# A change to a kernel

A Trainium2 kernel in raw Bass. Each change is traced through the code before it is run; then its result is given, and at the end why.

## The inputs

From the reference program:

~~~python
kernel_name = 'mk_hybrid_d2_jaxref_r8_9a4760'
~~~

The reference program's inputs, by name, type and shape:

~~~text
L0_attn_a_x: float32 [2, 512, 512]
L0_attn_a_Wq_d: float32 [512, 12]
L0_attn_a_bq_d: float32 [12]
L0_attn_a_W_qk: float32 [12, 128]
L0_attn_a_b_qk: float32 [128]
L0_attn_a_Wkv_d: float32 [512, 4]
L0_attn_a_bkv_d: float32 [4]
L0_attn_a_Wv_u: float32 [4, 512]
L0_attn_a_bv_u: float32 [512]
L0_attn_a_Wo: float32 [512, 512]
L0_attn_a_bo: float32 [512]
L0_attn_b_Wq: float32 [4096, 512]
L0_attn_b_Wkr: float32 [512, 512]
L0_attn_b_Wdk: float32 [512, 512]
L0_attn_b_Wupk: float32 [512, 512]
L0_attn_b_Wupv: float32 [1024, 512]
L0_attn_b_Wo: float32 [512, 4096]
L0_ffn_weight: float32 [512, 512]
L0_ffn_bias: float32 [512]
L0_ffn_lora_A: float32 [3, 16, 512]
L0_ffn_lora_B: float32 [3, 512, 16]
L0_ffn_lora_start_indices: int32 [4]
L1_attn_a_wq_a: float32 [192, 512]
L1_attn_a_q_norm_w: float32 [192]
L1_attn_a_wq_b: float32 [6144, 192]
L1_attn_a_wkv_a: float32 [128, 512]
L1_attn_a_kv_norm_w: float32 [64]
L1_attn_a_wkv_b: float32 [8192, 64]
L1_attn_a_wo: float32 [512, 4096]
L1_attn_b_qkv_w: float32 [512, 1536]
L1_attn_b_qkv_b: float32 [1536]
L1_attn_b_out_w: float32 [512, 512]
L1_attn_b_out_b: float32 [512]
L1_ffn_W_base: float32 [512, 512]
L1_ffn_b_base: float32 [512]
L1_ffn_W_router: float32 [8, 512]
L1_ffn_A: float32 [8, 16, 512]
L1_ffn_B: float32 [8, 512, 16]
~~~

## The kernel

This version passes the check below. Parts that the changes do not touch are left out, as marked.

~~~python
from contextlib import ExitStack
import numpy as np
import concourse.bass as bass
from concourse import mybir
F32 = mybir.dt.float32
F32R = mybir.dt.float32r
BF16 = mybir.dt.bfloat16
I32 = mybir.dt.int32
U16 = mybir.dt.uint16
U32 = mybir.dt.uint32
ALU = mybir.AluOpType
ACT = mybir.ActivationFunctionType
AX = mybir.AxisListType
P = 128
BATCH, SEQ, DIM = 2, 512, 512
TILES = BATCH * SEQ // P
QT = SEQ // P
KT = DIM // P
HEADS = 32
# ... lines 20 to 497 left out
def ffn1_chain(nc, m, d, prefix, project=False):
# ... lines 499 to 501 left out
    HALF = TILES // 2
# ... lines 503 to 505 left out
    with ExitStack() as ctx:
# ... lines 507 to 544 left out
        half = lambda x, q: x[:, HALF * q:HALF * (q + 1)]
# ... lines 546 to 568 left out
        def _(act):
# ... lines 570 to 586 left out
            def odds(q):
                act.wait_ge(s_gap, q + 1)
                act.activation(half(ratio, q), half(gap, q), ACT.Exp).then_inc(s_ratio, 1)
            def weighted_hi(q):
                act.wait_ge(s_turned, q + 1)
                act.activation(half(weightedT_hi, q), turned[:, :, :], ACT.Copy).then_inc(s_thi, 1)
# ... lines 593 to 653 left out
        def _(dve):
# ... lines 655 to 683 left out
            def choose(q):
                tiles = range(HALF * q, HALF * (q + 1))
                logit = half(routed, q)[:, :, ER:NA]
                numbers = expert_no[:, :].unsqueeze(1).broadcast_to([P, HALF, EXPERTS])
                by_expert = lambda x: half(x, q).broadcast_to([P, HALF, EXPERTS])
# ... lines 689 to 695 left out
                note(dve.tensor_copy(half(at1f, q), half(at1, q)[:, :, 0:1]))
                settle()
                note(dve.tensor_tensor(half(hot1, q), numbers, by_expert(at1f), ALU.is_equal))
                settle()
                note(dve.scalar_tensor_tensor(half(rest, q), half(hot1, q), -3.0e38, logit, ALU.mult, ALU.add))
# ... lines 701 to 704 left out
                dve.tensor_tensor(half(gap, q), half(top2, q)[:, :, 0:1], half(top1, q)[:, :, 0:1],
# ... lines 706 to 709 left out
                note(dve.tensor_copy(half(at2f, q), half(at2, q)[:, :, 0:1]))
                settle()
                note(dve.tensor_tensor(half(hot2, q), numbers, by_expert(at2f), ALU.is_equal))
            def share(q):
                tiles = range(HALF * q, HALF * (q + 1))
                by_expert = lambda x: half(x, q).broadcast_to([P, HALF, EXPERTS])
                dve.wait_ge(s_ratio, q + 1)
                note(dve.tensor_scalar(half(denom, q), half(ratio, q), 1.0, None, ALU.add))
                settle()
                note(dve.reciprocal(half(share1, q), half(denom, q)))
                settle()
                note(dve.tensor_tensor(half(share2, q), half(share1, q), half(ratio, q), ALU.mult))
                note(dve.tensor_tensor(half(hot1, q), half(hot1, q), by_expert(share1), ALU.mult))
                settle()
                note(dve.tensor_tensor(half(hot2, q), half(hot2, q), by_expert(share2), ALU.mult))
                settle()
                note(dve.tensor_tensor(half(combine, q), half(hot1, q), half(hot2, q), ALU.add))
# ... lines 727 to 732 left out
            def weighted_lo(q):
                dve.wait_ge(s_thi, q + 1)
                dve.tensor_tensor(half(weightedT_lo, q), turned[:, :, :], half(weightedT_hi, q).bitcast(F32),
# ... lines 736 to 818 left out
        def _(pe):
# ... lines 820 to 856 left out
            def base(t):
                if t >= 3:
                    pe.wait_ge(s_x, t - 2)
                for k in range(KT):
                    if t == 0:
                        pe.wait_ge(s_wlo, k + 1)
                    mm3(pe, y[t % 3][:, :], pair(xT_hi, xT_lo, slice(None), t, k), pair(w_hi, w_lo, slice(None), k),
# ... lines 864 to 872 left out
            def experts(t):
# ... lines 874 to 879 left out
                mm3(pe, y[t % 3][:, :], pair(weightedT_hi, weightedT_lo, slice(None), t), (wb_hi[:, :], wb_lo[:, :]),
# ... lines 881 to 927 left out
class Units:
    def __init__(self, n, per_turn, fills, together, vdim, causal=True, sum_in_v=False,
                 probs=None, o_sb=None, probsT_odd=None, score_banks=2):
# ... lines 931 to 938 left out
        if sum_in_v:
            self.recip = n.sb("recip", [P, BATCH, QT, together])
            self.o_sb = n.sb("o_sb", [P, BATCH, QT, P]) if o_sb is None else o_sb
# ... lines 942 to 944 left out
        if together == 1:
            self.probsT = n.sb("probsT", [P, 4, QT, P])
        else:
            shape = [P, QT, together, QT, P]
            self.probsT = [n.sb("probsT", shape), n.sb("probsT_odd", shape) if probsT_odd is None else probsT_odd]
# ... lines 950 to 953 left out
        self.s_pv, self.s_fill, self.s_hi, self.s_lo = [n.sem(k) for k in ("pv", "fill", "outhi", "outlo")]
    def pe_start(self, pe):
        for s in (self.s_scores, self.s_turned, self.s_pv, self.s_fill):
# ... lines 957 to 987 left out
    def times_v(self, pe, i, u, qt, fill, v_of):
        pe.wait_ge(self.s_copied[u % 2], done(i * (self.per_turn // 2) + u // 2))
        if qt == 0:
            pe.wait_ge(self.s_lo, done(i * self.fills + fill - len(self.out)))
        for k in range(self.keys(qt)):
            last = pe.matmul(self.out[fill % len(self.out)][:, qt, :], v_of(k), self.probsT[:, u % 4, k, :], start=k == 0,
                             stop=k == self.keys(qt) - 1)
        last.then_inc(self.s_fill if qt == QT - 1 else self.s_pv, 1)
# ... lines 996 to 998 left out
    def times_v_together(self, pe, i, h, fill, v_of):
        self.wait_probs(pe, i, h)
        pe.wait_ge(self.s_lo, done(i * self.fills + fill - len(self.out)))
        for k in range(QT):
            first = k if self.causal else 0
            for e in range(self.together):
                last = pe.matmul(self.out[fill % len(self.out)][e * self.vdim:(e + 1) * self.vdim, first:QT, :].rearrange(
                    "v t q -> v (t q)"), v_of(e, k), self.probsT[h % 2][:, k, e, first:QT, :].rearrange(
                    "p t q -> p (t q)"), start=k == 0, stop=k == QT - 1)
        last.then_inc(self.s_fill, 1)
    def back_to_tokens(self, pe, m, i, b, fill):
        pe.wait_ge(self.s_lo, done(i * self.fills + fill - 1))
        for qt in range(QT):
            last = pe.transpose(self.out[fill % len(self.out)][:, qt, :], self.o_sb[:, b, qt, :], m.ident[:, :])
# ... lines 1013 to 1033 left out
    def slot(self, u, qt):
        if self.together == 1:
            return self.probsT[:, u % 4, 0:self.keys(qt), :]
        return self.probsT[u // self.per_batch % 2][:, 0:self.keys(qt), u % self.together, qt, :]
# ... lines 1038 to 1043 left out
    def output(self, dve, i, b, fill):
        dve.wait_ge(self.s_fill, done(i * self.fills + fill))
        dve.tensor_copy(self.o_sb[:, b, :, :], self.out[fill % len(self.out)][:, :, :]).then_inc(self.s_lo, 1)
# ... lines 1047 to 1065 left out
class TwoPassUnits(Units):
    def __init__(self, n, fills, together, vdim, probsT_odd):
# ... lines 1068 to 1074 left out
        self.o_sb = n.sb("o_sb", [P, BATCH, QT, P])
        self.shifted = n.sb("shifted", [P, BATCH, QT, P], F32R)
        self.probsT = [n.sb("probsT", [P, QT, together, QT, P]), probsT_odd]
# ... lines 1078 to 1088 left out
    def of(self, i, b, u):
        return i * (BATCH * QT * self.together) + (b * (QT * self.together) + u)
    def score(self, pe, i, b, u, queries, keys):
        pe.wait_ge(self.s_max, done(self.of(i, b, u - 2)))
        pe.matmul(self.by_query[u % 2][:, :], queries, keys, start=True, stop=True).then_inc(self.s_scores, 1)
    def transpose_maxima(self, pe, m, i, b):
        pe.wait_ge(self.s_max, done(self.of(i, b, QT * self.together - 1)))
# ... lines 1096 to 1099 left out
    def score_by_key(self, pe, i, b, u, keys, rows):
        if u == 0:
            pe.wait_ge(self.s_shifted, done(i * BATCH + b))
        pe.wait_ge(self.s_exp, done(self.of(i, b, u - 2)))
        pe.matmul(self.by_key[u % 2][:, :], keys, self.shifted[rows, b, :, :].rearrange("p t q -> p (t q)"),
                  start=True, stop=True).then_inc(self.s_by_key, 1)
    def wait_probs(self, pe, i, b):
        pe.wait_ge(self.s_exp, done(self.of(i, b, QT * self.together - 1)))
    def maximum(self, dve, i, b, u, column):
        dve.wait_ge(self.s_scores, done(self.of(i, b, u)))
# ... lines 1110 to 1116 left out
    def exponential(self, act, i, b, u, fill):
        act.wait_ge(self.s_by_key, done(self.of(i, b, u)))
        act.wait_ge(self.s_fill, done(i * self.fills + fill - self.fills))
        act.activation(self.probsT[b][:, u // self.together, u % self.together, :, :].rearrange("p t q -> p (t q)"),
                       self.by_key[u % 2][:, :], ACT.Exp).then_inc(self.s_exp, 1)
def attn0a_block(nc, m, d, prefix):
    QLAT, KVLAT, HD = 12, 4, 16
    ROWS = 3 * KVLAT
    MAX_ROW, GROUP = ROWS, 32
    G, TURNS = 4, HEADS // 4
    STEPS = TURNS * BATCH
# ... lines 1128 to 1130 left out
    for step in range(STEPS + 1):
        if step >= 1:
            fills.append(("M", step - 1))
        if step + 1 < STEPS:
# ... lines 1135 to 1137 left out
    fills.append(("T", STEPS - 1))
    FILL = {f: at + 1 for at, f in enumerate(fills)}
    with ExitStack() as ctx:
# ... lines 1141 to 1158 left out
        values = n.sb("values", [P, TILES, HEADS, 2 * HD])
        negmax = n.sb("negmax", [P, 2, QT, P])
        recip = n.sb("recip", [P, 2, QT, G])
        o_sb = n.sb("o_sb", [P, 2, QT, P])
        probsT = [n.sb("probsT", [P, QT, G, QT, P]), m.probsT_odd]
# ... lines 1164 to 1170 left out
        s_aux, s_qpart, s_q, s_shifted = [n.sem(k) for k in ("aux", "qpart", "q", "shifted")]
        s_by_query, s_max, s_by_key, s_exp = [n.sem(k) for k in ("by_query", "max", "by_key", "exp")]
        s_pv, s_osb, s_recip, s_out = [n.sem(k) for k in ("pv", "osb", "recip", "tokens")]
        block = ctx.enter_context(nc.Block())
        LOADS = 6
        aux_flat = aux[:, :, :].rearrange("p t q -> p (t q)")
        @block.sync
        def _(sp):
            for dst, name in ((down[:, :, :], "a0_down"), (down_bias[:, :], "a0_down_bias"), (wqk[:, :], "a0_wqk"),
                              (wv[32:32 + KVLAT, :], "a0_wv"), (row_kind[:, :], "a0_row_kind")):
                src = d[name].rearrange("(k p) o -> p k o", p=P) if name == "a0_down" else d[name]
                sp.dma_start(dst, src).then_inc(s_load, 16)
            sp.dma_start(bv[:, :], d["a0_bv"].partition_broadcast(P)).then_inc(s_load, 16)
            sp.dma_start(out_bias[:, :], d["a0_bo"].partition_broadcast(P)).then_inc(s_out_bias, 16)
            sp.wait_ge(s_lo, 4)
            sp.wait_ge(s_lat, 4)
            m.prefetch(sp, 1, m.pre[1][:, :].rearrange("p (k o) -> p k o", k=KT),
                       d["ffn0_w"].rearrange("(k p) o -> p k o", p=P))
            sp.wait_ge(s_hi, 5)
            sp.wait_ge(s_kmix, 1)
            m.prefetch(sp, 0, m.pre[0][:, :].rearrange("p (k o) -> p k o", k=KT),
                       d["a0_wo"].rearrange("(k p) o -> p k o", p=P))
        @block.gpsimd
        def _(pool):
            pool.memset(negmax[:, :, :, :], 0.0).then_inc(s_ones, 1)
            pool.memset(values[:, :, :, HD:2 * HD], 0.0).then_inc(s_ones, 1)
            pool.wait_ge(s_ones, 2)
            pool.memset(values[:, :, :, HD:HD + 1], 1.0).then_inc(s_ones, 1)
            pool.wait_ge(s_out_bias, 16)
            for t in range(TILES):
                pool.tensor_tensor(m.x[:, t, :], m.x[:, t, :], out_bias[:, :], ALU.add).then_inc(s_biased, 1)
        @block.scalar
        def _(act):
            act.wait_ge(s_load, 16 * LOADS)
            act.activation(down_hi[:, :, :], down[:, :, :], ACT.Copy).then_inc(s_hi, 1)
            act.activation(wqk_hi[:, :], wqk[:, :], ACT.Copy).then_inc(s_hi, 1)
            act.activation(wv_hi[32:32 + KVLAT, :], wv[32:32 + KVLAT, :], ACT.Copy).then_inc(s_hi, 1)
            for g in range(4):
                act.wait_ge(s_lat, g + 1)
                act.activation(lat[:, g // 2, bass.ts(g % 2, SEQ)], proj[g % 2], ACT.Identity,
                               bias=down_bias[:, g // 2:g // 2 + 1]).then_inc(s_latev, 1)
            act.wait_ge(s_latev, 4)
            act.activation(lat_hi[:, :], lat[:, 1, :], ACT.Copy).then_inc(s_hi, 1)
            act.activation(key_part[:, :], lat[:, 0, :], ACT.Copy, scale=row_kind[:, 0:1]).then_inc(s_hi, 1)
            def signed_queries(step):
                act.wait_ge(s_aux, FILL["Q", step])
                if step >= 2:
                    act.wait_ge(s_q, step - 1)
                act.activation(query_part[:, step % 2, :], aux_flat, ACT.Copy, scale=row_kind[:, 2:3])\
                    .then_inc(s_qpart, 1)
            def exponential(step, u):
# ... lines 1222 to 1235 stand in the diff
                    if g == 0 and step >= 2:
                        exponential(step - 2, NU - 2)
                        exponential(step - 2, NU - 1)
# ... lines 1239 to 1246 stand in the diff
        def _(dve):
            for g, (lo, full, hi) in enumerate(((down_lo[:, :, :], down[:, :, :], down_hi[:, :, :]),
                                                (wqk_lo[:, :], wqk[:, :], wqk_hi[:, :]),
                                                (wv_lo[32:32 + KVLAT, :], wv[32:32 + KVLAT, :],
                                                 wv_hi[32:32 + KVLAT, :]))):
                dve.wait_ge(s_hi, g + 1)
                dve.tensor_tensor(lo, full, hi.bitcast(F32), ALU.subtract).then_inc(s_lo, 1)
            dve.wait_ge(s_hi, 4)
            dve.tensor_tensor(lat_lo[:, :], lat[:, 1, :], lat_hi[:, :].bitcast(F32), ALU.subtract).then_inc(s_lo, 1)
            dve.wait_ge(s_hi, 5)
            dve.scalar_tensor_tensor(keys[:, :], lat[:, 0, :], row_kind[:, 1:2], key_part[:, :].bitcast(F32),
                                     ALU.mult, ALU.add).then_inc(s_kmix, 1)
            for t in range(TILES):
                dve.wait_ge(s_vps, t + 1)
                dve.tensor_tensor(values[:, t, :, 0:HD], proj[t % 2].rearrange("p (h x) -> p h x", x=HD),
                                  bv[:, :].rearrange("p (h x) -> p h x", x=HD), ALU.add).then_inc(s_v, 1)
            def mix_queries(step):
                dve.wait_ge(s_qpart, step + 1)
                dve.scalar_tensor_tensor(queries[:, step % 2, :], aux_flat, row_kind[:, 3:4],
                                         query_part[:, step % 2, :].bitcast(F32), ALU.mult,
                                         ALU.add).then_inc(s_q, 1)
            def maximum(step, g):
                qt, a = divmod(g, 2)
                dve.wait_ge(s_by_query, NG * step + g + 1)
                if g == 0 and step >= 2:
                    dve.wait_ge(s_aux, FILL["M", step - 2])
                into = negmax[:, step % 2, qt, :].rearrange("p (j x) -> p j x", j=G)[:, 2 * a:2 * a + 2, MAX_ROW]
                dve.tensor_reduce(into, by_query[g % 2][:, :, :], AX.X, ALU.max, negate=True).then_inc(s_max, 1)
            def shift(step):
                dve.wait_ge(s_aux, FILL["M", step])
                if step >= 2:
                    dve.wait_ge(s_by_key, NU * (step - 1))
                dve.tensor_tensor(shifted[:, step % 2, :], aux_flat, queries[:, step % 2, :].bitcast(F32),
                                  ALU.add).then_inc(s_shifted, 1)
            def to_tokens(step):
                turn, b = divmod(step, BATCH)
                dve.wait_ge(s_aux, FILL["T", step])
                x = aux[:, :, :].rearrange("p t (g x) -> p t g x", g=G)
                dve.reciprocal(recip[:, step % 2, :, :], x[:, :, :, HD]).then_inc(s_recip, 1)
                dve.wait_ge(s_recip, step + 1)
                dve.tensor_tensor(m.tok[:, b * QT:(b + 1) * QT, bass.ts(turn, G * HD)].rearrange(
                    "p t (g x) -> p t g x", g=G), x[:, :, :, 0:HD],
                    recip[:, step % 2, :, :].unsqueeze(3).broadcast_to([P, QT, G, HD]), ALU.mult).then_inc(s_out, 1)
            mix_queries(0)
            dve.wait_ge(s_ones, 3)
            for step in range(STEPS + 2):
                for g in range(NG):
                    if step < STEPS:
                        maximum(step, g)
                    if g == 0 and 1 <= step <= STEPS:
                        shift(step - 1)
                    if g == 3 and step + 1 < STEPS:
# ... lines 1299 to 1302 left out
        def _(pe):
            pe.wait_ge(s_lo, 1)
            for g in range(4):
                if g >= 2:
                    pe.wait_ge(s_latev, g - 1)
                for k in range(KT):
                    last = mm3(pe, proj[g % 2], pair(down_hi, down_lo, slice(None), k, bass.ts(g // 2, P)),
                               pair(m.xnT_hi, m.xnT_lo, slice(None), k, bass.ts(g % 2, SEQ)),
                               start=k == 0, stop=k == KT - 1)
                last.then_inc(s_lat, 1)
            pe.wait_ge(s_lo, 4)
            pe.wait_ge(s_latev, 4)
            for t in range(TILES):
                if t >= 2:
                    pe.wait_ge(s_v, t - 1)
                mm3(pe, proj[t % 2], pair(lat_hi, lat_lo, slice(32, 32 + KVLAT), bass.ts(t, P)),
                    pair(wv_hi, wv_lo, slice(32, 32 + KVLAT)), start=True, stop=True).then_inc(s_vps, 1)
            def aux_free(fill):
                at = FILL[fill] - 2
                if at >= 0:
                    kind, step = fills[at]
                    pe.wait_ge({"Q": s_q, "M": s_shifted, "T": s_out}[kind], step + 1)
            def project_queries(step):
                turn, b = divmod(step, BATCH)
                aux_free(("Q", step))
                mm3(pe, aux_flat, pair(wqk_hi, wqk_lo, slice(None), bass.ts(turn, P)),
                    pair(lat_hi, lat_lo, slice(0, QLAT + 1), bass.ts(b, SEQ)), start=True, stop=True).then_inc(s_aux, 1)
            def turn_maxima(step):
                pe.wait_ge(s_max, NG * (step + 1))
                aux_free(("M", step))
                for qt in range(QT):
                    last = pe.transpose(aux[:, qt, :], negmax[:, step % 2, qt, :], m.ident[:, :])
                last.then_inc(s_aux, 1)
            def scores(step, g):
                qt, a = divmod(g, 2)
                b = step % BATCH
                if NG * step + g >= 2:
                    pe.wait_ge(s_max, NG * step + g - 1)
                if g == 0:
                    pe.wait_ge(s_q, step + 1)
                for e in range(2):
                    rows = slice(GROUP * (2 * a + e), GROUP * (2 * a + e + 1))
                    last = pe.matmul(by_query[g % 2][:, e, :], queries[rows, step % 2, bass.ts(qt, P)],
                                     keys[rows, bass.ts(b, SEQ)], start=True, stop=True)
                last.then_inc(s_by_query, 1)
            def scores_by_key(step, u):
                kt, j = divmod(u, G)
                b = step % BATCH
                if NU * step + u >= 2:
                    pe.wait_ge(s_exp, NU * step + u - 1)
                if u == 0:
                    pe.wait_ge(s_shifted, step + 1)
# ... lines 1355 to 1373 stand in the diff
                last.then_inc(s_aux, 1)
            project_queries(0)
            pe.wait_ge(s_v, TILES)
            pe.wait_ge(s_kmix, 1)
            pe.wait_ge(s_ones, 3)
            for step in range(STEPS + 2):
                for g in range(NG):
                    if step < STEPS:
# ... lines 1382 to 1397 stand in the diff
                        back_to_tokens(step - 2)
def attn0b_block(nc, m, d, prefix):
    G, TURNS, HD, ROT = 4, 8, 128, 64
    filled = list(m.pre_count)
    PAIRS = 2
    TILES_ALL = TURNS * TILES
    ROUNDS = PAIRS * TILES_ALL
    HEADS_ALL = TURNS * BATCH * G
    LEAD = 5
    FIRST, LAST = -LEAD, TILES_ALL + 1
    KV_WEIGHTS = 5
    kinds = [("D", x) for x in range(8)]
    for x in range(8):
        kinds += [("R", x), ("V", x)]
    for x in range(8):
        kinds += [("N", x), ("V", 8 + x)]
    PROJ = {f: at for at, f in enumerate(kinds)}
    def head_of(c):
        i, rest = divmod(c, BATCH * G)
        return (i,) + divmod(rest, G)
    def place(r):
        at, p = divmod(r, PAIRS)
        i, t = divmod(at, TILES)
        return at, i, t // QT, t % QT, p
    with ExitStack() as ctx:
        n = Names(nc, ctx, prefix)
        dram = lambda name, shape, dt: nc.dram_tensor(f"{prefix}_{name}", shape, dt, kind="Internal").ap()
        keys_hi, keys_lo = [dram(f"keys_{k}", (TURNS, 2, 2, 32, BATCH * SEQ), F32R) for k in ("hi", "lo")]
        vals = dram("vals", (TILES, P, TURNS * HD), F32)
        with ExitStack() as first:
            take_sb = lambda name, shape, dt=F32: first.enter_context(nc.sbuf_tensor(f"{prefix}_{name}", shape, dt))
            w_hi, w_lo = take_sb("w_hi", [P, 2, KT, DIM], F32R), take_sb("w_lo", [P, 2, KT, DIM], F32R)
            cT_hi, cT_lo = take_sb("cT_hi", [P, KT, TILES * P], F32R), take_sb("cT_lo", [P, KT, TILES * P], F32R)
            cos_k, sin_k = take_sb("cos_k", [P, SEQ]), take_sb("sin_k", [P, SEQ])
            by_cos, by_sin = take_sb("by_cos", [P, 2, SEQ]), take_sb("by_sin", [P, 2, SEQ])
            part_hi, part_lo = take_sb("part_hi", [P, 2, SEQ], F32R), take_sb("part_lo", [P, 2, SEQ], F32R)
            v_out = take_sb("v_out", [P, 2, DIM])
        q_cos, q_sin = n.sb("q_cos", [P, 2, SEQ]), n.sb("q_sin", [P, 2, SEQ])
        qT_hi, qT_lo = n.sb("qT_hi", [P, G, BATCH, SEQ], F32R), n.sb("qT_lo", [P, G, BATCH, SEQ], F32R)
        kT_hi, kT_lo = n.sb("kT_hi", [P, BATCH, SEQ], F32R), n.sb("kT_lo", [P, BATCH, SEQ], F32R)
        v_now = n.sb("v_now", [P, BATCH, QT, HD])
        w_in = [pre[:, :].rearrange("p (k o) -> p k o", k=KT) for pre in m.pre]
        wo_in, wo_hi, wo_lo = w_in[1], n.sb("wo_hi", [P, G, DIM], F32R), n.sb("wo_lo", [P, G, DIM], F32R)
        probs = n.sb("probs", [P, 2, PAIRS, SEQ])
        probsT = n.sb("probsT", [P, 2, QT, G, P])
        oT_hi, oT_lo = n.sb("oT_hi", [P, 2, G, P], F32R), n.sb("oT_lo", [P, 2, G, P], F32R)
        negmax, sums, recip = [n.sb(k, [P, 2, PAIRS]) for k in ("negmax", "sums", "recip")]
        wq_in = w_in[0].rearrange("p k (g x) -> p k g x", g=G)
        wq_hi, wq_lo = n.sb("wq_hi", [P, KT, G, HD], F32R), n.sb("wq_lo", [P, KT, G, HD], F32R)
        q_raw = n.sb("q_raw", [P, SEQ])
# ... lines 1448 to 1463 left out
        s_scores, s_max, s_exp, s_recip, s_scaled, s_turned, s_pv, s_ohi, s_olo = [
# ... lines 1465 to 1477 left out
        def _(sp):
# ... lines 1479 to 1494 left out
            def load_values(i, b):
                if i >= 1:
                    sp.wait_ge(s_pv, TILES * (i - 1) + QT * (b + 1))
                sp.dma_start(v_now[:, b, :, :], vals[b * QT:(b + 1) * QT, :, bass.ts(i, HD)].rearrange(
# ... lines 1499 to 1501 left out
            for at in range(16):
                half, t = divmod(at, TILES)
# ... lines 1504 to 1507 left out
                sp.dma_start(vals[t, :, bass.ts(half, DIM)], v_out[:, at % 2, :]).then_inc(s_vals[at % 2], 16)
# ... lines 1509 to 1518 left out
        def _(pool):
            def store_keys(f):
                at = PART[f]
                kind, (mt, b) = f[0], divmod(f[1], BATCH)
                half = 0 if kind == "R" else 1
                for part, keys, done_by in ((part_hi, keys_hi, s_phi), (part_lo, keys_lo, s_plo)):
                    pool.wait_ge(done_by, at + 1)
                    for s in range(2):
                        pool.dma_start(keys[2 * mt:2 * mt + 2, s, half, :, bass.ts(b, SEQ)],
# ... lines 1528 to 1590 left out
        def _(act):
# ... lines 1592 to 1661 left out
            def copy_second(r):
                at, i, b, qt, p = place(r)
                act.wait_ge(s_turned, 2 * r + 2)
                if at >= 2:
                    act.wait_ge(s_pv, at - 1)
                act.activation(probsT[:, at % 2, 0:qt + 1, 2 * p + 1, :], turned[:, 1, 0:qt + 1, :], ACT.Copy).then_inc(
                    s_copied[1], 1)
            def output_hi(at):
                act.wait_ge(s_pv, at + 1)
# ... lines 1671 to 1706 left out
        def _(dve):
# ... lines 1708 to 1716 left out
            def rotate_key(f):
# ... lines 1718 to 1723 left out
                for into, of in ((slice(0, 64), slice(64, P)), (slice(64, P), slice(0, 64))):
                    dve.tensor_tensor(by_sin[into, at % 2, :], x[of], sin_k[of, :], ALU.mult).then_inc(s_krot, 1)
# ... lines 1726 to 1754 left out
            def rotate(c):
# ... lines 1756 to 1760 left out
                for into, of in ((slice(0, 64), slice(64, P)), (slice(64, P), slice(0, 64))):
                    dve.tensor_tensor(q_sin[into, c % 2, :], x[of], sin_q[of, :], ALU.mult).then_inc(s_rope, 1)
# ... lines 1763 to 1777 left out
            def copy_first(r):
                at, i, b, qt, p = place(r)
                dve.wait_ge(s_turned, 2 * r + 1)
                if at >= 2:
                    dve.wait_ge(s_pv, at - 1)
                dve.tensor_copy(probsT[:, at % 2, 0:qt + 1, 2 * p, :], turned[:, 0, 0:qt + 1, :]).then_inc(s_copied[0], 1)
# ... lines 1784 to 1819 left out
        def _(pe):
# ... lines 1821 to 1832 left out
            def project_keys_values(f):
# ... lines 1834 to 1840 left out
                weights = lambda k: pair(w_hi, w_lo, slice(None), which % 2, k, slice(None))
                for k in range(KT):
                    if kind == "V":
                        lhs = pair(cT_hi, cT_lo, slice(None), k, bass.ts(x % 8, P))
                        rhs = pair(w_hi, w_lo, slice(None), which % 2, k)
                    else:
                        mt, b = divmod(x, BATCH)
                        lhs = pair(w_hi, w_lo, slice(None), which % 2, k, bass.ts(mt, P))
                        rhs = pair(m.xnT_hi, m.xnT_lo, slice(None), k, bass.ts(b, SEQ)) if kind in "DR" else pair(
                            cT_hi, cT_lo, slice(None), k, bass.ts(b, SEQ))
# ... lines 1851 to 1854 left out
            def project_queries(c):
# ... lines 1856 to 1863 left out
                for k in range(KT):
                    last = mm3(pe, query_bank(c), pair(wq_hi, wq_lo, slice(None), k, j),
                               pair(m.xnT_hi, m.xnT_lo, slice(None), k, bass.ts(b, SEQ)), start=k == 0, stop=k == KT - 1)
                last.then_inc(s_c, 1)
            def project_output(at):
# ... lines 1869 to 1874 left out
                for j in range(G):
                    if at % TILES == 0:
                        pe.wait_ge(s_wolo, G * (at // TILES) + j + 1)
                    last = mm3(pe, aux[:, :], pair(oT_hi, oT_lo, slice(None), at % 2, j), pair(wo_hi, wo_lo, slice(None), j),
                               start=j == 0, stop=j == G - 1)
                last.then_inc(s_e, 1)
            def score(r):
# ... lines 1882 to 1888 left out
                keys = pair(kT_hi, kT_lo, slice(None), b, slice(0, width))
                for e in range(PAIRS):
                    queries = pair(qT_hi, qT_lo, slice(None), 2 * p + e, b, bass.ts(qt, P))
# ... lines 1892 to 1908 left out
            def times_v(at):
                i, t = divmod(at, TILES)
                b, qt = divmod(t, QT)
                for copied in s_copied:
                    pe.wait_ge(copied, PAIRS * (at + 1))
                if at >= 1:
                    pe.wait_ge(s_olo, at)
                if qt == 0:
                    pe.wait_ge(s_vload[b], 16 * (i + 1))
                for k in range(qt + 1):
                    last = pe.matmul(out[:, :, :].rearrange("v g q -> v (g q)"), v_now[:, b, k, :],
                                     probsT[:, at % 2, k, :, :].rearrange("p g q -> p (g q)"), start=k == 0, stop=k == qt)
                last.then_inc(s_pv, 1)
            for at in range(FIRST, LAST + 1):
# ... lines 1923 to 1931 left out
                if 1 <= at <= TILES_ALL:
                    times_v(at - 1)
# ... lines 1934 to 1937 left out
def attn1a_block(nc, m, d, prefix):
    G, TURNS = 4, HEADS // 4
    QLORA, LAT, ROT, HD = 192, 64, 64, 128
# ... lines 1941 to 1944 left out
    PAIRS = 2
# ... lines 1946 to 1949 left out
    SCALE = float(1.0 / np.sqrt(np.float32(HD + ROT)))
# ... lines 1951 to 1968 left out
    with ExitStack() as ctx:
# ... lines 1970 to 1975 left out
        probsT = [n.sb(f"probsT{i}", [P, QT, PAIRS, QT, P]) for i in range(2)]
# ... lines 1977 to 1986 left out
        wq_hi, wq_lo = n.sb("wq_hi", [P, 2, G, HD], F32R), n.sb("wq_lo", [P, 2, G, HD], F32R)
        part_a, part_b = n.sb("part_a", [P, 2, G * ROT]), n.sb("part_b", [P, 2, G * ROT])
        q_tok = n.sb("q_tok", [P, 2, G, HD])
# ... lines 1990 to 2009 left out
        s_scores, s_max, s_exp, s_turned, s_pv, s_recip, s_wide, s_row, s_on, s_ohi, s_olo = [
# ... lines 2011 to 2013 left out
        def half(y, heads, h):
# ... lines 2015 to 2051 left out
        def _(pool):
# ... lines 2053 to 2062 left out
            def add_rotated(i, t):
# ... lines 2064 to 2067 left out
                pool.tensor_tensor(q_tok[:, t % 2, :, LAT:HD], by_head(part_a[:, t % 2, :]), by_head(part_b[:, t % 2, :]),
# ... lines 2069 to 2089 left out
        def _(act):
# ... lines 2091 to 2107 left out
            def copy_second(r):
                i, b, pr, qt, h = place(r)
                act.wait_ge(s_turned, 2 * r + 2)
                if h >= 2:
                    act.wait_ge(s_pv, PV_STEPS * (h - 1))
                act.activation(probsT[h % 2][:, 0:qt + 1, 1, qt, :], turned[:, 0:qt + 1, :], ACT.Copy).then_inc(
# ... lines 2114 to 2138 left out
            def rotary_weights_hi(i):
# ... lines 2140 to 2142 left out
                for k, rows in ((0, P), (1, Q2)):
                    act.activation(wq_hi[0:rows, k, :, LAT:HD], wr_in[0:rows, k, :, :], ACT.Copy,
# ... lines 2145 to 2191 left out
        def _(dve):
# ... lines 2193 to 2202 left out
            def rotate_key(t):
# ... lines 2204 to 2207 left out
                for h in range(2):
                    dve.tensor_tensor(half(b, 1, h), half(x, 1, 1 - h), half(sin_k[:, t % QT, :], 1, h),
# ... lines 2210 to 2229 left out
            def copy_first(r):
                i, b, pr, qt, h = place(r)
                dve.wait_ge(s_turned, 2 * r + 1)
                if h >= 2:
                    dve.wait_ge(s_pv, PV_STEPS * (h - 1))
                dve.tensor_copy(probsT[h % 2][:, 0:qt + 1, 0, qt, :], turned[:, 0:qt + 1, :]).then_inc(s_copied[0], 1)
# ... lines 2236 to 2240 left out
            def rotate(i, t):
# ... lines 2242 to 2245 left out
                x = by_head(aux[FILL["C", i, t] % 2][:, :])[:, :, LAT:HD]
                dve.tensor_tensor(by_head(part_a[:, t % 2, :]), x, cos_q[:, t % QT, :].unsqueeze(1).broadcast_to([P, G, ROT]),
                                  ALU.mult).then_inc(s_rope, 1)
                for h in range(2):
                    dve.tensor_tensor(half(part_b[:, t % 2, :], G, h), x[:, :, (1 - h) * 32:(2 - h) * 32],
# ... lines 2251 to 2256 left out
            def rotary_weights_lo(i):
                dve.wait_ge(s_rhi, 2 * i + 2)
                for k, rows in ((0, P), (1, Q2)):
                    dve.scalar_tensor_tensor(wq_lo[0:rows, k, :, LAT:HD], wr_in[0:rows, k, :, :],
                                             q_norm[0:rows, k:k + 1], wq_hi[0:rows, k, :, LAT:HD].bitcast(F32),
# ... lines 2262 to 2275 left out
            def divide(i, h):
                dve.wait_ge(s_row, h + 1)
                dve.wait_ge(s_pv, PV_STEPS * (h + 1))
# ... lines 2279 to 2306 left out
        def _(pe):
            pe.wait_ge(s_walo, 1)
            for t in range(TILES):
                if t >= 2:
                    pe.wait_ge(s_acopy, t - 1)
                for k in range(KT):
                    last = mm3(pe, aux[t % 2][:, 0:NA], pair(m.xnT_hi, m.xnT_lo, slice(None), k, bass.ts(t, P)),
                               pair(wa_hi, wa_lo, slice(None), k), start=k == 0, stop=k == KT - 1)
# ... lines 2315 to 2358 left out
            def project_queries(i, t):
# ... lines 2360 to 2363 left out
                for k in range(2):
                    last = mm3(pe, aux[FILL["C", i, t] % 2][:, :], pair(latT_hi, latT_lo, slice(None), k, bass.ts(t, P)),
# ... lines 2366 to 2375 left out
            def project_output(i, t):
# ... lines 2377 to 2382 left out
                for pr in range(PAIRS):
                    last = mm3(pe, aux[FILL["E", i, t] % 2][:, :],
                               pair(oT_hi, oT_lo, slice(None), PAIRS * b + pr, bass.ts(qt, P)),
                               pair(wo_hi, wo_lo, slice(None), pr), start=pr == 0, stop=pr == PAIRS - 1)
# ... lines 2387 to 2393 left out
            def score(r):
# ... lines 2395 to 2400 left out
                keys = pair(latT_hi, latT_lo, slice(None), 2, bass.ds(b * SEQ, width))
                for e in range(PAIRS):
                    queries = pair(qT_hi, qT_lo, slice(None), 2 * pr + e, bass.ts(t, P))
# ... lines 2404 to 2421 left out
            def times_v(h, kts):
                b = h // PAIRS % BATCH
                if kts[0] == 0:
                    pe.wait_ge(s_copied[0], QT * (h + 1))
                    pe.wait_ge(s_copied[1], QT * (h + 1))
                    if h >= 1:
                        pe.wait_ge(s_on, h)
                for k in kts:
                    for e in range(PAIRS):
                        last = pe.matmul(out[e * LAT:(e + 1) * LAT, k:QT, :].rearrange("v t q -> v (t q)"),
                                         lat_tok[:, b * QT + k, QLORA:QLORA + LAT],
                                         probsT[h % 2][:, k, e, k:QT, :].rearrange("p t q -> p (t q)"),
                                         start=k == 0, stop=k == QT - 1)
                last.then_inc(s_pv, 1)
            for r in range(FIRST, LAST + 1):
# ... lines 2437 to 2446 left out
                if 0 <= h < GROUPS and step < PV_STEPS:
                    times_v(h, ((0,), (1,), (2, 3))[step])
# ... lines 2449 to 2459 left out
def attn1b_block(nc, m, d, prefix):
    G, TURNS, HD = 4, HEADS // 4, 16
    PAIRS, ROWS = 2, 64
    USED = 3 * HD
    STEPS = TURNS * BATCH
# ... lines 2465 to 2468 left out
    BY_KEY = [(0, (0,)), (0, (1,)), (0, (2,)), (0, (3,)), (1, (0,)), (1, (1,)), (1, (2,)), (1, (3,)),
# ... lines 2470 to 2473 left out
    for step in range(STEPS + 2):
        if 1 <= step <= STEPS:
# ... lines 2476 to 2481 left out
    with ExitStack() as ctx:
# ... lines 2483 to 2492 left out
        probsT = [n.sb("probsT", [P, QT, G, QT, P]), m.probsT_odd]
        shifted = n.sb("shifted", [P, 2, PAIRS, SEQ], F32R)
        o_sb = n.sb("o_sb", [P, 2, QT, P])
# ... lines 2496 to 2501 left out
        values = n.sb("values", [P, TILES, HEADS, 2 * HD])
# ... lines 2503 to 2520 left out
        s_pv, s_osb, s_recip, s_out = [n.sem(k) for k in ("pv", "osb", "recip", "tokens")]
# ... lines 2522 to 2524 left out
        def columns(step):
            return bass.ts(step // BATCH, G * HD)
        def tiles(step):
            b = step % BATCH
            return slice(b * QT, (b + 1) * QT)
# ... lines 2530 to 2549 left out
        def _(pool):
            pool.memset(negmax[:, :, :, :, :], 0.0).then_inc(s_zero, 1)
            pool.memset(values[:, :, :, HD:2 * HD], 0.0).then_inc(s_zero, 1)
            pool.wait_ge(s_zero, 2)
            pool.memset(values[:, :, :, HD:HD + 1], 1.0).then_inc(s_zero, 1)
# ... lines 2555 to 2570 left out
            def spread_out(i):
# ... lines 2572 to 2574 left out
                for copy in ((0, 1), (0, 2))[kind]:
                    pool.dma_start(into[:, copy * HD:(copy + 1) * HD, :], part_hi[:, i % 2, :]).then_inc(s_spread[i % 2], 16)
                copy = (2, 1)[kind]
                pool.wait_ge(s_lo, i + 1)
                pool.dma_start(into[:, copy * HD:(copy + 1) * HD, :], part_lo[:, i % 2, :]).then_inc(s_spread[i % 2], 16)
            def load(step):
                heads = slice(G * (step // BATCH), G * (step // BATCH) + G)
# ... lines 2582 to 2599 left out
            def keep_causal(step, kt):
                pool.wait_ge(s_exp, NU * step + EXP_OF_KT[kt])
                probs = probsT[step % 2][:, kt, :, kt, :]
                pool.affine_select(probs, probs, [[0, G], [1, P]], ALU.is_ge, zero, base=0,
                                   channel_multiplier=-1).then_inc(s_causal, 1)
            for step in range(STEPS):
                for kt in range(QT):
                    keep_causal(step, kt)
                if step + 3 < STEPS:
# ... lines 2609 to 2614 left out
        def _(act):
# ... lines 2616 to 2636 left out
            def exponential(step, u):
                kt, js = BY_KEY[u]
                width = (QT - kt) * P
                act.wait_ge(s_by_key, NU * step + u + 1)
                if u == 0 and step >= 2:
                    act.wait_ge(s_pv, QT * (step - 1))
                into = probsT[step % 2][:, kt, js[0]:js[-1] + 1:2, kt:QT, :].rearrange("p g t q -> p g (t q)")
                act.activation(into, by_key[u % 2][:, 0:len(js) * width].rearrange("p (g x) -> p g x", x=width),
                               ACT.Exp).then_inc(s_exp, 1)
            def output(step):
                act.wait_ge(s_pv, QT * (step + 1))
                if step >= 2:
                    act.wait_ge(s_aux, FILL["T", step - 2])
                act.activation(o_sb[:, step % 2, :, :], out[:, :, :], ACT.Copy).then_inc(s_osb, 1)
# ... lines 2651 to 2661 left out
            for step in range(STEPS + 2):
                for g in range(NG):
# ... lines 2664 to 2666 left out
                    if g >= 1 and 1 <= step <= STEPS:
                        exponential(step - 1, 2 * g - 2)
                        exponential(step - 1, 2 * g - 1)
                    if g == 2 and step >= 2:
                        output(step - 2)
        @block.vector
        def _(dve):
# ... lines 2674 to 2696 left out
            def take_values(t):
                dve.wait_ge(s_proj, NB + t + 1)
                dve.tensor_tensor(values[:, t, :, 0:HD], proj[t % 2].rearrange("p (h x) -> p h x", x=HD),
                                  bias_v[:, :].rearrange("p (h x) -> p h x", x=HD), ALU.add).then_inc(s_v, 1)
# ... lines 2701 to 2720 left out
            def to_tokens(step):
                dve.wait_ge(s_aux, FILL["T", step])
                x = aux[:, :, :].rearrange("p t (g x) -> p t g x", g=G)
                dve.reciprocal(recip[:, step % 2, :, :], x[:, :, :, HD]).then_inc(s_recip, 1)
                dve.wait_ge(s_recip, step + 1)
                dve.tensor_tensor(m.tok[:, tiles(step), columns(step)].rearrange("p t (g x) -> p t g x", g=G),
                                  x[:, :, :, 0:HD], recip[:, step % 2, :, :].unsqueeze(3).broadcast_to([P, QT, G, HD]),
# ... lines 2728 to 2739 left out
            for step in range(STEPS + 2):
                for g in range(NG):
                    if step < STEPS:
                        maximum(step, g)
                    if g == 0 and 1 <= step <= STEPS:
# ... lines 2745 to 2749 left out
        def _(pe):
            mask = m.mask[:, 1, :]
            def project(i):
# ... lines 2753 to 2757 left out
                for k in range(KT):
                    last = mm3(pe, proj[i % 2], pair(w_hi, w_lo, slice(None), kind, k, bass.ts(mt, P)),
                               pair(m.xnT_hi, m.xnT_lo, slice(None), k, bass.ts(b, SEQ)),
# ... lines 2761 to 2767 left out
            def project_values(t):
# ... lines 2769 to 2772 left out
                for k in range(KT):
                    last = mm3(pe, proj[t % 2], pair(m.xnT_hi, m.xnT_lo, slice(None), k, bass.ts(t, P)),
                               pair(w_hi, w_lo, slice(None), 0, k), start=k == 0, stop=k == KT - 1)
# ... lines 2776 to 2792 left out
            def scores(step, g):
# ... lines 2794 to 2800 left out
                for i, a in enumerate(range(PAIRS) if p is None else (p,)):
                    for e in range(2):
                        rows = slice(ROWS * e, ROWS * (e + 1))
# ... lines 2804 to 2815 left out
            def scores_by_key(step, u):
                kt, js = BY_KEY[u]
                width = (QT - kt) * P
                if NU * step + u >= 2:
                    pe.wait_ge(s_exp, NU * step + u - 1)
                if u in (0, 2):
                    pe.wait_ge(s_shifted, PAIRS * step + u // 2 + 1)
                for i, j in enumerate(js):
                    a, e = divmod(j, 2)
                    rows = slice(ROWS * e, ROWS * (e + 1))
                    last = pe.matmul(by_key[u % 2][:, i * width:(i + 1) * width],
                                     k_mix[rows, step % 3, a, bass.ts(kt, P)], shifted[rows, step % 2, a, kt * P:SEQ],
                                     start=True, stop=True)
                last.then_inc(s_by_key, 1)
            def times_v(step, kt):
                turn, b = divmod(step, BATCH)
                pe.wait_ge(s_causal, QT * step + kt + 1)
                if kt == 0 and step >= 1:
                    pe.wait_ge(s_osb, step)
                for j in range(G):
                    last = pe.matmul(out[2 * HD * j:2 * HD * (j + 1), kt:QT, :].rearrange("v t q -> v (t q)"),
                                     values[:, b * QT + kt, G * turn + j, :],
                                     probsT[step % 2][:, kt, j, kt:QT, :].rearrange("p t q -> p (t q)"),
                                     start=kt == 0, stop=kt == QT - 1)
                last.then_inc(s_pv, 1)
            def back_to_tokens(step):
                pe.wait_ge(s_osb, step + 1)
                aux_free(("T", step))
                for qt in range(QT):
                    last = pe.transpose(aux[:, qt, :], o_sb[:, step % 2, qt, :], m.ident[:, :])
# ... lines 2846 to 2858 left out
            for step in range(STEPS + 2):
                for g in range(NG):
                    if step < STEPS:
                        scores(step, g)
                    if g == 0 and step >= 2:
                        scores_by_key(step - 2, NU - 2)
                        scores_by_key(step - 2, NU - 1)
                    if g >= 1 and 1 <= step <= STEPS:
                        scores_by_key(step - 1, 2 * g - 2)
                        scores_by_key(step - 1, 2 * g - 1)
                    if step < STEPS:
                        hide_later(step, g)
                    if g == 0 and 1 <= step <= STEPS:
                        turn_maxima(step - 1)
                    if g < 3 and step >= 2:
                        times_v(step - 2, g + 1)
                    if g == 4 and step >= 2:
                        back_to_tokens(step - 2)
                    if g == 4 and 1 <= step <= STEPS:
                        times_v(step - 1, 0)
# ... lines 2879 to 2883 left out
    both = np.zeros((DIM, P), np.float32)
# ... lines 2885 to 2920 left out
class Model:
    def __init__(self, nc, ctx):
# ... lines 2923 to 2925 left out
        self.probsT_odd = ctx.enter_context(nc.sbuf_tensor("probsT_odd", [P, QT, 4, QT, P], F32))
# ... lines 2927 to 2942 left out
    def prefetch(self, eng, i, into, of):
        eng.dma_start(into, of).then_inc(self.s_pre[i], 16)
# ... lines 2945 to 2989 left out
    both, signed = np.concatenate([cos, cos], 1), np.concatenate([-sin, sin], 1)
# ... lines 2991 to 3032 left out
~~~

## The check

Each version is built for the chip and then run in the instruction-level simulator with its race detector on. The run must end, and the outputs must be finite and agree with the reference within bounds. A version can fail by a data race, a semaphore race, a deadlock, NaN or inf, wrong values, a read of memory that it has not written, or a refusal by the build. The simulator fills memory that was never written with NaN and refuses most reads of bytes that still belong to an earlier tile.

## Change 1, to the kernel above

~~~diff
--- before.py
+++ after.py
@@ -1222,14 +1222,15 @@
                 kt, j = divmod(u, G)
                 act.wait_ge(s_by_key, NU * step + u + 1)
                 if u == 0 and step >= 2:
-                    act.wait_ge(s_pv, QT * (step - 1))
+                    act.wait_ge(s_pv, 2 * QT * (step - 1))
                 act.activation(probsT[step % 2][:, kt, j, :, :].rearrange("p t q -> p (t q)"), by_key[u % 2][:, :],
                                ACT.Exp).then_inc(s_exp, 1)
-            def output(step):
-                act.wait_ge(s_pv, QT * (step + 1))
+            def output(step, half):
+                act.wait_ge(s_pv, 2 * QT * step + 2 * (QT - 1) + half + 1)
                 if step >= 2:
                     act.wait_ge(s_aux, FILL["T", step - 2])
-                act.activation(o_sb[:, step % 2, :, :], out[:, :, :], ACT.Copy).then_inc(s_osb, 1)
+                act.activation(o_sb[:, step % 2, 2 * half:2 * half + 2, :], out[:, 2 * half:2 * half + 2, :],
+                               ACT.Copy).then_inc(s_osb, 1)
             signed_queries(0)
             for step in range(STEPS + 2):
                 for g in range(NG):
@@ -1239,8 +1240,8 @@
                     if g >= 1 and 1 <= step <= STEPS:
                         exponential(step - 1, 2 * g - 2)
                         exponential(step - 1, 2 * g - 1)
-                    if g == 2 and step >= 2:
-                        output(step - 2)
+                    if g in (2, 3) and step >= 2:
+                        output(step - 2, g - 2)
                     if g == 3 and step + 1 < STEPS:
                         signed_queries(step + 1)
         @block.vector
@@ -1355,19 +1356,20 @@
                 rows = slice(GROUP * j, GROUP * (j + 1))
                 pe.matmul(by_key[u % 2][:, :], keys[rows, bass.ts(b * QT + kt, P)], shifted[rows, step % 2, :],
                           start=True, stop=True).then_inc(s_by_key, 1)
-            def times_v(step, kt):
+            def times_v(step, kt, half):
                 turn, b = divmod(step, BATCH)
                 pe.wait_ge(s_exp, NU * step + G * (kt + 1))
                 if kt == 0 and step >= 1:
-                    pe.wait_ge(s_osb, step)
+                    pe.wait_ge(s_osb, 2 * (step - 1) + half + 1)
+                of = slice(2 * half, 2 * half + 2)
                 for j in range(G):
-                    last = pe.matmul(out[2 * HD * j:2 * HD * (j + 1), :, :].rearrange("v t q -> v (t q)"),
+                    last = pe.matmul(out[2 * HD * j:2 * HD * (j + 1), of, :].rearrange("v t q -> v (t q)"),
                                      values[:, b * QT + kt, G * turn + j, :],
-                                     probsT[step % 2][:, kt, j, :, :].rearrange("p t q -> p (t q)"),
-                                     start=kt == 0, stop=kt == QT - 1)
+                                     probsT[step % 2][:, kt, j, of, :].rearrange("p t q -> p (t q)"),
+                                     start=kt == 0 and half == 0, stop=kt == QT - 1)
                 last.then_inc(s_pv, 1)
             def back_to_tokens(step):
-                pe.wait_ge(s_osb, step + 1)
+                pe.wait_ge(s_osb, 2 * (step + 1))
                 aux_free(("T", step))
                 for qt in range(QT):
                     last = pe.transpose(aux[:, qt, :], o_sb[:, step % 2, qt, :], m.ident[:, :])
@@ -1382,16 +1384,18 @@
                         scores(step, g)
                     if g == 0 and step >= 2:
                         scores_by_key(step - 2, NU - 2)
+                    if g >= 1 and 1 <= step <= STEPS:
+                        scores_by_key(step - 1, 2 * g - 2)
+                    if g < 4 and step >= 2:
+                        times_v(step - 2, 2 + g // 2, g % 2)
+                    if g >= 4 and 1 <= step <= STEPS:
+                        times_v(step - 1, (g - 4) // 2, g % 2)
+                    if g == 0 and step >= 2:
                         scores_by_key(step - 2, NU - 1)
                     if g >= 1 and 1 <= step <= STEPS:
-                        scores_by_key(step - 1, 2 * g - 2)
                         scores_by_key(step - 1, 2 * g - 1)
                     if g == 0 and 1 <= step <= STEPS:
                         turn_maxima(step - 1)
-                    if g in (0, 2) and step >= 2:
-                        times_v(step - 2, 2 + g // 2)
-                    if g in (4, 6) and 1 <= step <= STEPS:
-                        times_v(step - 1, (g - 4) // 2)
                     if g == 2 and step + 1 < STEPS:
                         project_queries(step + 1)
                     if g == 5 and step >= 2:
~~~

### Trace

1. The diff, hunk by hunk.
   - ACT `exponential`: the threshold on `s_pv` before `probsT[step % 2]` is overwritten becomes `2 * QT * (step - 1)`.
   - ACT `output(step, half)`: it reads two of the four 128-column blocks of PSUM `out`, writes the same blocks of `o_sb[:, step % 2]`, waits on `s_pv` and `s_aux`, and increments `s_osb` once per half.
   - ACT loop: output runs at g = 2 (half 0) and g = 3 (half 1).
   - PE `times_v(step, kt, half)`: it writes 256 columns of `out`, its `s_osb` wait is per half, and `start` is set only for kt 0, half 0. `back_to_tokens` waits for `2 * (step + 1)`.
   - PE loop: the halves go to g = 0..3 and g = 4..7, between the two `scores_by_key` calls of each g.

2. Counts of `s_pv`. PE issues for one step: g 4 (0,0), g 5 (0,1), g 6 (1,0), g 7 (1,1), then in the next trip g 0 (2,0), g 1 (2,1), g 2 (3,0), g 3 (3,1). The uses `2 * g - 2`, `NU - 2`, `NU - 1`, with u reaching kt = 3 and j = 3, give NU = 16 and NG = 8. That is 8 increments per step. (3,0) makes 8*step+7 and (3,1) makes 8*step+8; `2 * QT * step + 2 * (QT - 1) + half + 1` gives 7 and 8 at step 0, 15 and 16 at step 1. `exponential(2, 0)` waits for 8, which is all of step 0, the previous user of `probsT[0]`. These agree.

3. Counts of `s_osb`. There are two per step, half 0 giving 2*step+1 and half 1 giving 2*step+2. `times_v(1, 0, 0)` waits for 1, `times_v(1, 0, 1)` for 2, and `back_to_tokens(0)` for 2. The last step waits for 2*STEPS, which the last `output` supplies. Both semaphores have one incrementing engine, so no other increment can meet these waits.

4. Does any wait come before what it needs? `times_v(step-1, 0, ·)` at g = 4 needs exponentials up to u = 3, and `scores_by_key` has been issued to u = 6. kt 1 at g = 6 needs u = 7, with u = 10 issued. kt 2 at the next g = 0 needs u = 11, with u = 14 issued. kt 3 at g = 2 needs u = 15, issued at g = 0. ACT's `output(step-2, 1)` at g = 3 needs PE's (3,1) at g = 3, which sits behind `scores_by_key(step-1, 4)` and needs only exponential u = 2, which ACT does at g = 2 first. `output(step-2, 0)` at ACT g = 2 needs (3,0), which sits behind `scores_by_key(step-1, 2)` and needs exponential u = 0. PE's g = 4 wait on half 0 needs an ACT instruction from g = 2. No cycle shows.

5. Accumulation bits. `out` is addressed as [P, QT, P], and the old matmul wrote 4 x 128 fp32 = 2048 bytes per partition, one bank in all; each j writes 32 partitions, one quadrant. (0,0) with `start` clears the bits of the entire bank in that quadrant, as the Trainium skill's PSUM page states. (0,1) then has `start` false, meets clear bits in columns 256..511 and overwrites. kt 1..3 accumulate in both halves. Matmuls complete in program order, so (0,0) clears before (0,1) writes. The clear leaves data intact, so the not yet copied half 1 of the previous step keeps its values. Arithmetic closes.

6. Operands. `out[..., of, :]` rearranges 2 x 128 contiguous columns, and `probsT[step % 2][:, kt, j, of, :]` matches with 256. Row offsets 32*j remain legal. ACT reads PSUM and writes SBUF, both allowed. `o_sb` is written in disjoint blocks, and `back_to_tokens` reads after both.

7. Can ACT read `out` while PE writes that bank? `output(0, 0)` waits for `s_pv` 7, that is (3,0), issued by PE at g = 2 of trip step = 2. The next write into the bank is (3,1) at g = 3, columns 256..511 of the same partitions. Candidates that could order it after ACT's read:
   - `times_v` itself waits only on `s_exp` 16*(0) + 4*4 = 16; its `s_osb` wait applies for kt 0 alone.
   - `scores_by_key(1, 4)` in front waits for `s_exp` 16+3, exponential u = 2, which ACT runs before exponential u = 3 and before `output(0, 0)`.
   - `scores_by_key(1, 3)` waits for exponential u = 1, earlier still.
   - `scores(2, 3)` waits on `s_max` from DVE, whose `maximum` waits on `s_by_query` and an earlier `M` fill.
   - `project_queries(3)` at g = 2 passes `aux_free`, for DVE work around `aux`; the preceding fill is `M` of step 1 by the `fills` pattern printed (the rest is left out), freed by `s_shifted`.
   None of these leads to the `s_osb` increment of half 0.

8. The reverse order: could (3,1) always finish before the read? `output(0, 0)` waits for 7, not 8, and its `s_aux` wait starts only at step 2 and concerns an older `T` fill. So ACT's read of columns 0..255 and PE's write of columns 256..511 have no order. The Trainium skill says two engines on the same bank and quadrant at once collide whether or not the bytes are the same. The four j matmuls cover all four quadrants and ACT reads all 128 partitions, so no quadrant separation helps. The old code waited for `QT * (step + 1)`, after the last write of the step; that protection is gone.

9. The second crossing. `times_v(1, 0, 0)` at g = 4 waits for `s_osb` 1, half 0 only, while `output(0, 1)`, issued at ACT g = 3, may still be reading columns 256..511. `scores_by_key(1, 6)` in front waits for exponential u = 4, which precedes `output(0, 1)` on ACT. This is another unordered pair in the bank. It recurs each step except where no next step exists.

10. Weighing. Counts, bits, shapes and progress hold, and no bytes overlap, so values would come out right without collisions. The bank is shared between an ACT read and a PE write with no semaphore either way, from the first `output` on, in every step. The forecast is a PSUM bank conflict, reported as a race; the remaining doubt is whether the detector orders by bank or by bytes only.

Verdict before the run: it fails with a data race (chance of passing: 12 in 100).

### Result

The version failed with a data race.

~~~text
PsumBankConflict: PSUM bank conflict (core 0): Activation READ(attn0a_out) and the earlier PE WRITE(attn0a_out) both use PSUM bank 7, partitions 0-31, and nothing orders them: the earlier instruction is PE instruction #214 and engine Activation is only synchronized with PE instructions through #207.
Prior Instruction I-1684 :  PE Matmult wait:S[attn0a_exp]>=16 out=[dt.float32@attn0a_out_set+256:[[512, 32], [1, 256]]] in=[dt.float32@attn0a_probsT_set+6400:[[8192, 128], [1, 256]], dt.float32@attn0a_values_set+3072:[[8192, 128], [1, 32]]] start_tensor_calc=False stop_tensor_calc=True tile_size=(128, 32) tile_position=(0, 0) 
Current Instruction I-373 : ACT Activation wait:S[attn0a_pv]>=7 out=[dt.float32@attn0a_o_sb_set:[[1024, 128], [1, 256]]] in=[dt.float32@attn0a_out_set:[[512, 128], [1, 256]], 0, 1, 0] func=ActivationFunctionType.Copy  update:S[attn0a_osb]++1
~~~

## Trying a fix

Steps 7 and 8 found this fault: `wait:S[attn0a_pv]>=7` orders ACT I-373 after (3,0) only, while PE #214, I-1684 with `out` offset 256, is (3,1), in the same bank 7. Step 9's pair at `s_osb` needs the same cure, since half 0's wait omits half 1's read.

~~~diff
--- before.py
+++ after.py
@@ -1227,5 +1227,5 @@
                                ACT.Exp).then_inc(s_exp, 1)
             def output(step, half):
-                act.wait_ge(s_pv, 2 * QT * step + 2 * (QT - 1) + half + 1)
+                act.wait_ge(s_pv, 2 * QT * (step + 1))
                 if step >= 2:
                     act.wait_ge(s_aux, FILL["T", step - 2])
@@ -1361,5 +1361,5 @@
                 pe.wait_ge(s_exp, NU * step + G * (kt + 1))
                 if kt == 0 and step >= 1:
-                    pe.wait_ge(s_osb, 2 * (step - 1) + half + 1)
+                    pe.wait_ge(s_osb, 2 * step)
                 of = slice(2 * half, 2 * half + 2)
                 for j in range(G):
~~~

Both halves of `output` now follow (3,1), and (0,0) of the next step follows both reads, so the bank changes hands in order. The added risk is a deadlock. ACT at g = 2 waits for PE's g = 3, whose `scores_by_key` needs only exponential u = 2, already done; PE's g = 4 needs ACT's g = 3, whose exponential u = 5 already has its scores. The split matmuls and copies stay. Left-out lines leave a small doubt. Chance of passing: 90 in 100.

The patched version stopped with an error in the simulator.

~~~text
RuntimeError: I-1684: start=False matmul into attn0a_out outside an open accumulation group in that PSUM bank (none started, already stopped, or the data belongs to another group): missing start=True?
~~~

### A second try, on top of the first

The run shows the first fault gone and another one that it hid: the bank conflict is no longer reported, and the same matmul, I-1684, now stops the run on its own flags. By the first message it is (3,1) for j = 0: `probsT` offset 6400 is 3*2048 + 256, and its stop flag is True. The change opens one group per quadrant, at (0,0), through `start=kt == 0 and half == 0`, but left `stop=kt == QT - 1`. PE issues (3,0) at g = 2 and (3,1) at g = 3, so (3,0) closes the group and (3,1) arrives with start False and no open group. (0,1), (1,1) and (2,1) passed because the group was still open. The stop belongs to (3,1) alone. A second start would instead clear half 0's bits.

~~~diff
--- before.py
+++ after.py
@@ -1367,5 +1367,5 @@
                                      values[:, b * QT + kt, G * turn + j, :],
                                      probsT[step % 2][:, kt, j, of, :].rearrange("p t q -> p (t q)"),
-                                     start=kt == 0 and half == 0, stop=kt == QT - 1)
+                                     start=kt == 0 and half == 0, stop=kt == QT - 1 and half == 1)
                 last.then_inc(s_pv, 1)
             def back_to_tokens(step):
~~~

Each quadrant now has one group per step: opened by (0,0), closed by (3,1), eight matmuls in PE order. Both `output` halves read after (3,1), and the next (0,0) follows both reads. The new risk is that columns 0..255 never receive a stop of their own, which matters only if the simulator tracks stops by column. The message speaks of the group in the bank, so that is unlikely. Counts and waits stay as in the first repair. Chance of passing: 84 in 100.

The patched version passed the check.

The last run confirms that the two waits and the moved stop pass together (not run on a chip). The first try's run could not itself show the bank conflict gone: it stopped at I-1684, before `s_pv` could reach the count that `output` now waits for. The `s_osb` hunk was never tested alone, so the need for it is argued, not proven. The patch cures the fault and keeps the split matmuls and copies. It gives up the overlap of `output(step, 0)` with (3,1), and of `output(step, 1)` with the next (0,0). Half 1's `s_osb` wait adds nothing after half 0's.

## Why change 1 failed

The first rule is from the Trainium skill's PSUM page: two engines may not be on one PSUM bank and quadrant at once, even at different bytes. Before the change `output` waited for `QT * (step + 1)`, and `times_v` at kt 0 waited for the copy of the whole bank, so both directions were ordered.

The second rule is the simulator's: halves that share one start in one bank and quadrant are one accumulation group, and here only its last matmul may carry the stop. The same page says the stop flag has no observable effect on the hardware, so moving the stop only satisfies the simulator; the two waits are what remove the fault that a chip could meet.

The first fault would show on a chip if the two accesses overlapped in time: the page reports `PSUM_COLLISION`, with colliding reads mostly returning wrong data (not run).

The trace in hindsight. The conflict was found before the run. Step 7 decided it, and step 8 closed the reverse order. Step 7's remark on `project_queries(3)` leaned on left-out `fills` lines. The doubt in step 10, whether the detector orders by bank or by bytes, is settled: it reports the bank although the columns are disjoint. Step 5 followed `start` through both halves but not `stop`, so the early stop showed only in the first try's run. The second crossing, in step 9, is named by no message; the patched version orders it by the wait for `2 * step`.

To carry over. When a copy out of one PSUM bank is split into column halves with a semaphore count per half, check that the other half's matmuls are ordered against each copy in both directions, because the bank and quadrant are shared although the columns are not. When the matmuls are split under one start, check that the stop moves to the last half as well.
